# A change to a kernel

A Trainium2 kernel in raw Bass. Each change is traced through the code before it is run; then its result is given, and at the end why.

## The inputs

The reference program's inputs, by name, type and shape:

~~~text
x: float32 [4, 256, 256]
ctx_1024: float32 [4, 256, 128]
g_xattn: float32 [1]
g_ffn: float32 [1]
L0_xattn_in_proj_w: float32 [256, 128]
L0_xattn_conv_w: float32 [256, 4]
L0_xattn_conv_b: float32 [256]
L0_xattn_x_proj_w: float32 [40, 256]
L0_xattn_dt_proj_w: float32 [256, 8]
L0_xattn_dt_proj_b: float32 [256]
L0_xattn_A_log: float32 [256, 16]
L0_xattn_D: float32 [256]
L0_ffn_gate_w: float32 [256, 8]
L0_ffn_gate_b: float32 [8]
L0_ffn_expert_w: float32 [8, 256, 256]
L0_ffn_expert_b: float32 [8, 256]
~~~

## The kernel

This version passes the check below. Parts that the changes do not touch are left out, as marked.

~~~python
from contextlib import ExitStack
import concourse.bass as bass
from concourse import mybir
F32 = mybir.dt.float32
BF16 = mybir.dt.bfloat16
U32 = mybir.dt.uint32
ALU = mybir.AluOpType
ACT = mybir.ActivationFunctionType
P = 128
NB = 4
L = 256
DC = 4
DI = 256
DM = 128
NS = 16
DR = 8
NE = 8
H = DI // P
STRIP = 32
NJ = P // STRIP
GC = P // NS
NK = STRIP // GC
SB = H * NK
STEPS = NB * SB
NT = L // P
XD = DR + 2 * P
BANK = 512
JB = BANK // L
NU = NJ // JB
PARTS = 3
EPS = 1e-5
RESET = 1.0e30
A_LEAST = 1e-27
PAIR = 2
UNITS = NT * NE
RING = 4
DIRECT = 3
SUM_LAG = 3
COLS = {}
_at = 0
for _name, _n in (("conv_w", H * DC), ("conv_b", H), ("dt_b", H), ("a_log", H * NK * NJ), ("d", H), ("g", 2),
                  ("gate_b", NE), ("gate_w", 2 * NE), ("iota", NE), ("power", NB * H)):
    COLS[_name] = slice(_at, _at + _n)
    _at += _n
NCOLS = _at
PREPARE = (("dt_lo", -13), ("b_rep", -13), ("c_rep", -12), ("dt0", -12), ("dt1", -11), ("soft", -10), ("delta", -9),
           ("high", -8), ("rest", -8), ("mid", -6), ("low", -6))
PREPARE_1 = (("dt_lo", 0), ("b_rep", 0), ("c_rep", 0), ("dt0", 1), ("dt1", 1), ("soft", 1), ("delta", 2),
             ("high", 2), ("rest", 2), ("mid", 4), ("low", 4))
FINISH = (("gate", 2), ("residual", 3), ("normalize", 5), ("choose", 6))
UNITS_FROM = 6
UNITS_PER_STEP = 3
def extra(b, unit):
    tile, e = divmod(unit, NE)
    return {NE // 2 - 1: [("fold", b, tile)], NE - 1: [("combine", b, tile)]}.get(e, [])
def schedule():
    at = [[] for _ in range(STEPS + 1)]
    for b in range(1, NB):
        for name, step in PREPARE_1 if b == 1 else PREPARE:
            at[(0 if b == 1 else SB * b) + step].append((name, b))
    for b in range(NB - 1):
        for name, step in FINISH:
            at[min(SB * (b + 1) + step, STEPS)].append((name, b))
    left = []
    for b in range(NB - 1):
        step = SB * (b + 1) + UNITS_FROM
        for unit in range(UNITS):
            here = [("expert", b, unit)] + extra(b, unit)
            if step < STEPS:
                at[step] += here
                step += unit % UNITS_PER_STEP == UNITS_PER_STEP - 1
            else:
                left += here
    b = NB - 1
    tail = at[STEPS]
    tail.append(("gate", b))
    for name, ahead in (("residual", 3), ("normalize", 4), ("choose", 4)):
        tail += left[:ahead] + [(name, b)]
        left = left[ahead:]
    tail += left
    for unit in range(UNITS):
        tail += [("expert", b, unit)] + extra(b, unit)
    return at
SCHEDULE = schedule()
def flamingo_block(nc, ctxt, inpt, xpt, dtwt, vecs, ident_in, pick_in, gather_in, direct_in, x_in, ew_in, eb_in, out):
    es = ExitStack()
    with es:
        def sb(name, shape, dt=F32):
            return es.enter_context(nc.sbuf_tensor(name, shape, dt))
        def pb(name, shape):
            return es.enter_context(nc.psum_tensor(name, shape, F32))
        def sem(name):
            return es.enter_context(nc.semaphore(name))
        turn = nc.dram_tensor("turn", (NB, PARTS * 2 * H, P, L), BF16).ap()
# ... lines 95 to 103 left out
        xs = sb("xs", [P, NB, H, L])
        ew = sb("ew", [P, 2, NE * DI])
        eb = sb("eb", [P, NE * DI // P])
        a_exp = sb("a_exp", [P, H * NK * NJ])
        a_neg = sb("a_neg", [P, H * NK * NJ])
        tanh_g = sb("tanh_g", [P, 2])
        half_tanh = sb("half_tanh", [P, 1])
        gate_z = sb("gate_z", [P, NB, H, L])
        stats = sb("stats", [P, NB * H, 6])
        moments = sb("moments", [P, NB * H, 2])
        var_eps = sb("var_eps", [P, NB * H])
        rstd = sb("rstd", [P, NB * H])
        neg_mean_rstd = sb("neg_mean_rstd", [P, NB * H])
        ebp = sb("ebp", [P, PARTS, NE * DI // P], BF16)
        eb_rest = sb("eb_rest", [P, NE * DI // P])
        eb_rows = sb("eb_rows", [PARTS, NE * DI], BF16)
        ones = sb("ones", [PARTS, P], BF16)
        conv = sb("conv", [P, H, NB * L])
        u = sb("u", [P, NB, H, L])
        dt_lo = sb("dt_lo", [DR, 2, L])
        b_rep = sb("b_rep", [P, 3, L])
        c_rep = sb("c_rep", [P, 3, L])
# ... lines 126 to 138 left out
        yd = sb("yd", [P, H, L])
        yz = sb("yz", [P, H, L])
# ... lines 141 to 159 left out
        ld_ctx = [sem(f"ld_ctx{q}") for q in range(NB // PAIR)]
        ld_w, ld_xp, ld_vec, ld_sel, ld_x = sem("ld_w"), sem("ld_xp"), sem("ld_vec"), sem("ld_sel"), sem("ld_x")
        ld_direct = sem("ld_direct")
        ld_eb, ld_ew, eb_moved = sem("ld_eb"), sem("ld_ew"), sem("eb_moved")
        turned_out, turned_in, stored = sem("turned_out"), sem("turned_in"), sem("stored")
        ones_made, eb_split = sem("ones_made"), sem("eb_split")
        z_vars, z_rstd, z_bias, z_gated = sem("z_vars"), sem("z_rstd"), sem("z_bias"), sem("z_gated")
        tanh_done, a_exped, a_made = sem("tanh_done"), sem("a_exped"), sem("a_made")
        in_ready, tap_done, conv_done, u_done = sem("in_ready"), sem("tap_done"), sem("conv_done"), sem("u_done")
        sp_abs_done, sp_exped, sp_lned = sem("sp_abs_done"), sem("sp_exped"), sem("sp_lned")
        vals_done, high_done, rest_done, mid_done, low_done = (
            sem("vals_done"), sem("high_done"), sem("rest_done"), sem("mid_done"), sem("low_done"))
        work_ready = sem("work_ready")
        work_free = [sem(f"work_free{s}") for s in range(2)]
        delta_ready, du_ready, dbu_done, da_ready = (
            sem("delta_ready"), sem("du_ready"), sem("dbu_done"), sem("da_ready"))
        scanned, scaled, summed, y_read = sem("scanned"), sem("scaled"), sem("summed"), sem("y_read")
        yz_done, x1_vars, x1_rstd, xn_done = sem("yz_done"), sem("x1_vars"), sem("x1_rstd"), sem("xn_done")
        masks_done, folded, res_done = sem("masks_done"), sem("folded"), sem("res_done")
        dve_step = sem("dve_step")
        def in_bank(q, h):
            return (delta_ps[:, 0, :], delta_ps[:, 1, :], du_ps[:, 0, :], du_ps[:, 1, :])[q * H + h]
        def v(name, i=None):
            s = vec[:, COLS[name]]
            return s if i is None else s[:, i:i + 1]
        all_tasks = [("dt_lo", 0), ("b_rep", 0), ("c_rep", 0), ("dt0", 0), ("dt1", 0)]
        all_tasks += [task for tasks in SCHEDULE for task in tasks]
        order = {}
        def enlist(*item):
            order[item] = len(order)
        for task in all_tasks:
            kind, b = task[0], task[1]
# ... lines 192 to 201 left out
            elif kind == "expert":
                enlist(*task)
        def open_slot(pe, *item):
            k = order[item]
            if k >= 2:
                pe.wait_ge(work_free[k % 2], k // 2)
            return work[:, k % 2, 0:L]
        def await_slot(eng, *item):
            eng.wait_ge(work_ready, order[item] + 1)
            return work[:, order[item] % 2, 0:L]
        def await_read(eng, *item):
            k = order[item]
            eng.wait_ge(work_free[k % 2], k // 2 + 1)
        def free_of(*item):
            return work_free[order[item] % 2]
        def fold(eng, alu, b, t):
            s = (b * NT + t) % 2
            for e in (NE // 2 - 2, NE // 2 - 1):
                await_read(eng, "expert", b, t * NE + e)
            alu.tensor_tensor(relus[:, s, 0:2 * DI], relus[:, s, 0:2 * DI], relus[:, s, 2 * DI:4 * DI],
                              ALU.add).then_inc(folded, 1)
        block = es.enter_context(nc.Block())
        @block.sync
        def _(sp):
# ... lines 226 to 235 left out
            def turn_parts(b):
# ... lines 237 to 242 left out
                if b >= 2:
                    sp.wait_ge(delta_ready, NU * SB * (b - 1))
                    sp.wait_ge(du_ready, NU * SB * (b - 1))
                for part in range(PARTS):
                    source = turn[b, part * 2 * H:(part + 1) * 2 * H].rearrange("vh (j c) l -> c (vh j) l", c=STRIP)
                    sp.dma_start(stack[part * STRIP:(part + 1) * STRIP, b % 2].rearrange("c v n l -> c (v n) l"),
                                 source).then_inc(turned_in, 16)
            def store(b, t):
                sp.wait_ge(res_done, b * NT + t + 1)
                sp.dma_start(out[b, t * P:(t + 1) * P, :], x1[:, b, t, :]).then_inc(stored, 16)
# ... lines 253 to 266 left out
        def _(pool):
            nc.gpsimd.memset(ones[:], 1.0).then_inc(ones_made, 1)
            pool.wait_ge(ld_eb, 16)
            nc.gpsimd.tensor_copy(ebp[:, 0, :], eb[:]).then_inc(eb_split, 1)
            pool.wait_ge(eb_split, 1)
            nc.gpsimd.tensor_tensor(eb_rest[:], eb[:], ebp[:, 0, :], ALU.subtract).then_inc(eb_split, 1)
            pool.wait_ge(eb_split, 2)
            nc.gpsimd.tensor_copy(ebp[:, 1, :], eb_rest[:]).then_inc(eb_split, 1)
            pool.wait_ge(eb_split, 3)
            nc.gpsimd.tensor_tensor(eb[:], eb_rest[:], ebp[:, 1, :], ALU.subtract).then_inc(eb_split, 1)
            pool.wait_ge(eb_split, 4)
            nc.gpsimd.tensor_copy(ebp[:, 2, :], eb[:]).then_inc(eb_split, 1)
            pool.wait_ge(ld_vec, 16)
            pool.wait_ge(z_vars, 1)
            nc.gpsimd.tensor_tensor(rstd[:], var_eps[:], v("power"), ALU.pow).then_inc(z_rstd, 1)
            def rest(b):
                pool.wait_ge(high_done, b + 1)
                if b:
                    pool.wait_ge(mid_done, b)
                nc.gpsimd.tensor_tensor(vals_rest[:], vals[:], parts[:, b % 2, 0], ALU.subtract).then_inc(rest_done, 1)
            def low(b):
                pool.wait_ge(mid_done, b + 1)
                nc.gpsimd.tensor_tensor(parts[:, b % 2, 2], vals_rest[:], parts[:, b % 2, 1], ALU.subtract).then_inc(low_done, 1)
            def power(b):
                pool.wait_ge(x1_vars, b + 1)
                nc.gpsimd.tensor_tensor(rstd2[:, b, :], var_eps2[:, b, :], v("power")[:, 0:NT],
                                        ALU.pow).then_inc(x1_rstd, 1)
            def fold_here(b, t):
                if b < NB - 1:
                    fold(pool, nc.gpsimd, b, t)
            run = {"rest": rest, "low": low, "residual": power, "fold": fold_here}
            rest(0)
            low(0)
            for i in range(STEPS):
                b = i // SB
                pool.wait_ge(scanned, NU * (i + 1))
                if i >= RING:
                    pool.wait_ge(summed, i - RING + 1)
                c_wide = c_rep[:, b % 3, :].rearrange("p (a l) -> p a l", a=1).broadcast_to([P, NJ, L])
                nc.gpsimd.tensor_tensor(scaled_state[:, i % RING], state[:, i % RING, :].rearrange("p (j l) -> p j l", j=NJ),
                                        c_wide, ALU.mult).then_inc(scaled, 1)
                for task in SCHEDULE[i]:
                    if task[0] in run:
# ... lines 310 to 312 left out
                    run[task[0]](*task[1:])
        @block.scalar
        def _(act):
            act.dma_start(vec[:], vecs).then_inc(ld_vec, 16)
            act.dma_start(xs[:], x_in.rearrange("b (h p) l -> p (b h) l", p=P)).then_inc(ld_x, 16)
            act.dma_start(eb[:], eb_in).then_inc(ld_eb, 16)
            act.wait_ge(ld_vec, 16)
            nc.scalar.activation(tanh_g[:], v("g"), ACT.Tanh).then_inc(tanh_done, 1)
            def activate_u(q):
                cols = slice(q * PAIR * L, (q + 1) * PAIR * L)
                for h in range(H):
                    act.wait_ge(in_ready, H * q + h + 1)
                    nc.scalar.activation(conv[:, h, cols], in_bank(q, h), ACT.Identity, bias=v("conv_b", h),
                                         scale=v("conv_w", h * DC + DC - 1)).then_inc(tap_done, 1)
                for h in range(H):
                    act.wait_ge(conv_done, H * q + h + 1)
                    nc.scalar.activation(u[:, q * PAIR:(q + 1) * PAIR, h, :],
                                         conv[:, h, cols].rearrange("p (b l) -> p b l", b=PAIR),
                                         ACT.Silu).then_inc(u_done, 1)
            activate_u(0)
            act.wait_ge(z_bias, 1)
            for b in range(NB):
                for h in range(H):
                    t = b * H + h
                    nc.scalar.activation(gate_z[:, b, h, :], xs[:, b, h, :], ACT.Silu, scale=rstd[:, t:t + 1],
                                         bias=neg_mean_rstd[:, t:t + 1]).then_inc(z_gated, 1)
            activate_u(1)
            nc.scalar.preload_act_table_set("natural_log_exp_and_others")
            nc.scalar.activation(a_exp[:], v("a_log"), ACT.Exp).then_inc(a_exped, 1)
            def copy_rep(name, rep, b):
                if b >= 3:
                    act.wait_ge(dbu_done, NU * SB * (b - 2))
                    act.wait_ge(scaled, SB * (b - 2))
                ps = await_slot(act, name, b)
                nc.scalar.activation(rep[:, b % 3, :], ps, ACT.Copy).then_inc(free_of(name, b), 1)
            def soften(h, b):
                ps = await_slot(act, f"dt{h}", b)
                if b:
                    act.wait_ge(vals_done, b)
                nc.scalar.activation(sp_abs[:, h, :], ps, ACT.Abs, bias=v("dt_b", h)).then_inc(sp_abs_done, 1)
                nc.scalar.activation(sp_relu[:, h, :], ps, ACT.Relu, bias=v("dt_b", h)).then_inc(
                    free_of(f"dt{h}", b), 1)
            def soft(b):
                act.wait_ge(sp_abs_done, H * (b + 1))
                nc.scalar.activation(sp_exp[:], sp_abs[:], ACT.Exp, scale=-1.0).then_inc(sp_exped, 1)
                act.wait_ge(sp_exped, b + 1)
                nc.scalar.activation(sp_ln[:], sp_exp[:], ACT.Ln, bias=1.0).then_inc(sp_lned, 1)
            def high(b):
                act.wait_ge(vals_done, b + 1)
                if b >= 2:
                    act.wait_ge(turned_out, 16 * (b - 1))
                nc.scalar.activation(parts[:, b % 2, 0], vals[:], ACT.Copy).then_inc(high_done, 1)
            def mid(b):
                act.wait_ge(rest_done, b + 1)
                nc.scalar.activation(parts[:, b % 2, 1], vals_rest[:], ACT.Copy).then_inc(mid_done, 1)
            def copy_xnt(b):
                for t in range(NT):
                    ps = await_slot(act, "xt", b, t)
                    nc.scalar.activation(xnt[:, b, t], ps.rearrange("p (k c) -> p k c", k=2), ACT.Copy).then_inc(
                        free_of("xt", b, t), 1)
            def expert(b, unit):
                tile, e = b * NT + unit // NE, unit % NE
                if e == 0:
                    act.wait_ge(masks_done, b + 1)
                    if tile >= 2:
                        act.wait_ge(res_done, tile - 1)
                ps = await_slot(act, "expert", b, unit)
                nc.scalar.activation(relus[:, tile % 2, e * DI:(e + 1) * DI], ps, ACT.Relu,
                                     scale=mask[:, b, unit // NE, e:e + 1]).then_inc(free_of("expert", b, unit), 1)
            run = {"b_rep": lambda b: copy_rep("b_rep", b_rep, b), "c_rep": lambda b: copy_rep("c_rep", c_rep, b),
                   "dt0": lambda b: soften(0, b), "dt1": lambda b: soften(1, b), "soft": soft, "high": high,
                   "mid": mid, "normalize": copy_xnt, "expert": expert}
            for name in ("b_rep", "c_rep", "dt0", "dt1", "soft", "high", "mid"):
                run[name](0)
            act.wait_ge(a_made, 1)
            for i in range(STEPS):
                for m in range(NU * i, NU * i + NU):
                    act.wait_ge(delta_ready, m + 1)
                    for j in range(JB):
                        at = m % (NU * SB) * JB + j
                        strip = delta_ps[:, m % 3, j * L:(j + 1) * L]
                        ins = nc.scalar.activation(strip, strip, ACT.Exp, scale=a_neg[:, at:at + 1])
                    ins.then_inc(da_ready, 1)
                for task in SCHEDULE[i]:
                    if task[0] in run:
# ... lines 398 to 402 left out
        def _(dve):
            steps = [0]
            def link(ins):
                steps[0] += 1
                ins.then_inc(dve_step, 1)
                dve.wait_ge(dve_step, steps[0])
            def convolve(q):
                cols = slice(q * PAIR * L, (q + 1) * PAIR * L)
                step_of = [0] * H
                for lag in range(1, DC):
                    for h in range(H):
                        ps = in_bank(q, h).rearrange("p (b l) -> p b l", b=PAIR)
                        acc = conv[:, h, cols].rearrange("p (b l) -> p b l", b=PAIR)
                        if lag == 1:
                            dve.wait_ge(tap_done, H * q + h + 1)
                        else:
                            dve.wait_ge(dve_step, step_of[h])
                        ins = nc.vector.scalar_tensor_tensor(
                            out=acc[:, :, lag:], in0=ps[:, :, :L - lag], scalar=v("conv_w", h * DC + DC - 1 - lag),
                            in1=acc[:, :, lag:], op0=ALU.mult, op1=ALU.add)
                        if lag < DC - 1:
                            steps[0] += 1
                            step_of[h] = steps[0]
                            ins.then_inc(dve_step, 1)
                        else:
                            ins.then_inc(conv_done, 1)
            convolve(0)
            dve.wait_ge(ld_x, 16)
            for t in range(NB * H):
                last = nc.vector.bn_stats(stats[:, t, :], xs[:, t // H, t % H, :])
            link(last)
            for t in range(NB * H):
                last = nc.vector.bn_aggr(moments[:, t, :], stats[:, t, :])
            link(last)
            nc.vector.tensor_scalar(var_eps[:], moments[:, :, 1], EPS, None, ALU.add).then_inc(z_vars, 1)
            dve.wait_ge(z_rstd, 1)
            nc.vector.scalar_tensor_tensor(out=neg_mean_rstd[:], in0=moments[:, :, 0], scalar=-1.0, in1=rstd[:],
                                           op0=ALU.mult, op1=ALU.mult).then_inc(z_bias, 1)
            convolve(1)
            dve.wait_ge(a_exped, 1)
            nc.vector.tensor_scalar(a_neg[:], a_exp[:], A_LEAST, -1.0, ALU.max, ALU.mult).then_inc(a_made, 1)
            dve.wait_ge(tanh_done, 1)
            link(nc.vector.tensor_scalar(half_tanh[:], tanh_g[:, 1:2], 0.5, None, ALU.mult))
            def copy_dt_lo(b):
                ps = await_slot(dve, "dt_lo", b)
                nc.vector.tensor_copy(dt_lo[:, b % 2, :], ps[0:DR, :]).then_inc(free_of("dt_lo", b), 1)
            def delta(b):
                dve.wait_ge(sp_exped, b + 1)
                link(nc.vector.tensor_scalar(sp_rest[:], sp_exp[:], 1.0, -1.0, ALU.add, ALU.add))
                link(nc.vector.tensor_tensor(sp_fix[:], sp_exp[:], sp_rest[:], ALU.subtract))
                dve.wait_ge(sp_lned, b + 1)
                link(nc.vector.tensor_tensor(sp_rest[:], sp_ln[:], sp_fix[:], ALU.add))
                if b:
                    dve.wait_ge(rest_done, b)
                if b == 1:
                    dve.wait_ge(delta_ready, NU * DIRECT)
                link(nc.vector.tensor_tensor(vals[:, 0], sp_relu[:], sp_rest[:], ALU.add))
                dve.wait_ge(u_done, H * (b // PAIR + 1))
                link(nc.vector.tensor_tensor(vals[:, 1], vals[:, 0], u[:, b], ALU.mult))
                nc.vector.memset(vals[:, 0, :, 0:1], RESET).then_inc(vals_done, 1)
            def make_dbu(m):
                b = m // (NU * SB)
                dve.wait_ge(du_ready, m + 1)
                if m % (NU * SB) == 0:
                    await_read(dve, "b_rep", b)
                if m >= 3:
                    dve.wait_ge(scanned, m - 2)
                b_wide = b_rep[:, b % 3, :].rearrange("p (a l) -> p a l", a=1).broadcast_to([P, JB, L])
                nc.vector.tensor_tensor(dbu[:, m % 3, :].rearrange("p (j l) -> p j l", j=JB),
                                        du_ps[:, m % 2, :].rearrange("p (j l) -> p j l", j=JB), b_wide,
                                        ALU.mult).then_inc(dbu_done, 1)
            def scan(m):
                dve.wait_ge(dbu_done, m + 1)
                dve.wait_ge(da_ready, m + 1)
                if m % NU == 0 and m >= NU * RING:
                    dve.wait_ge(scaled, m // NU - RING + 1)
                cols = slice(m % NU * BANK, (m % NU + 1) * BANK)
                nc.vector.tensor_tensor_scan(state[:, m // NU % RING, cols], delta_ps[:, m % 3, :], dbu[:, m % 3, :],
                                             0.0, ALU.mult, ALU.add).then_inc(scanned, 1)
            def gate(b):
                dve.wait_ge(summed, (b + 1) * SB)
                for h in range(H):
                    ins = nc.vector.scalar_tensor_tensor(out=yd[:, h, :], in0=u[:, b, h, :], scalar=v("d", h),
                                                         in1=y_ps[:, h, :], op0=ALU.mult, op1=ALU.add)
                ins.then_inc(y_read, 1)
                dve.wait_ge(y_read, b + 1)
                dve.wait_ge(z_gated, H * (b + 1))
                nc.vector.tensor_tensor(yz[:], yd[:], gate_z[:, b], ALU.mult).then_inc(yz_done, 1)
            def residual(b):
                for t in range(NT):
                    ps = await_slot(dve, "yt", b, t)
                    nc.vector.scalar_tensor_tensor(out=x1[:, b, t, :], in0=ps, scalar=tanh_g[:, 0:1],
                                                   in1=xs[:, b, t, :], op0=ALU.mult,
                                                   op1=ALU.add).then_inc(free_of("yt", b, t), 1)
                for t in range(NT):
                    await_read(dve, "yt", b, t)
                    last = nc.vector.bn_stats(stats2[:, b, t, :], x1[:, b, t, :])
                link(last)
                for t in range(NT):
                    last = nc.vector.bn_aggr(moments2[:, b, t, :], stats2[:, b, t, :])
                link(last)
                nc.vector.tensor_scalar(var_eps2[:, b, :], moments2[:, b, :, 1], EPS, None, ALU.add).then_inc(
                    x1_vars, 1)
            def normalize(b):
                dve.wait_ge(x1_rstd, b + 1)
                for t in range(NT):
                    if b:
                        await_read(dve, "xt", b - 1, t)
                    nc.vector.tensor_scalar(xn[:, t, :], x1[:, b, t, :], moments2[:, b, t, 0:1], rstd2[:, b, t:t + 1],
                                            ALU.subtract, ALU.mult).then_inc(xn_done, 1)
            def choose(b):
                ps = await_slot(dve, "logits", b)
                gate_b = v("gate_b").rearrange("p (a e) -> p a e", a=1).broadcast_to([P, NT, NE])
                nc.vector.tensor_tensor(logits[:], ps[:, 0:NT * NE].rearrange("p (t e) -> p t e", t=NT), gate_b,
                                        ALU.add).then_inc(free_of("logits", b), 1)
                await_read(dve, "logits", b)
                for t in range(NT):
# ... lines 520 to 529 left out
                link(last)
                nc.vector.tensor_tensor(mask[:, b], mask0[:], mask1[:], ALU.add).then_inc(masks_done, 1)
            def fold_here(b, t):
                if b == NB - 1:
                    fold(dve, nc.vector, b, t)
            def combine(b, t):
                s = (b * NT + t) % 2
                for e in (NE - 2, NE - 1):
                    await_read(dve, "expert", b, t * NE + e)
                link(nc.vector.tensor_tensor(relus[:, s, 4 * DI:6 * DI], relus[:, s, 4 * DI:6 * DI],
                                             relus[:, s, 6 * DI:8 * DI], ALU.add))
                dve.wait_ge(folded, b * NT + t + 1)
                link(nc.vector.tensor_tensor(relus[:, s, 0:2 * DI], relus[:, s, 0:2 * DI],
                                             relus[:, s, 4 * DI:6 * DI], ALU.add))
                link(nc.vector.tensor_tensor(relus[:, s, 0:DI], relus[:, s, 0:DI], relus[:, s, DI:2 * DI], ALU.add))
                nc.vector.scalar_tensor_tensor(out=x1[:, b, t, :], in0=relus[:, s, 0:DI], scalar=half_tanh[:, 0:1],
                                               in1=x1[:, b, t, :], op0=ALU.mult, op1=ALU.add).then_inc(res_done, 1)
            run = {"dt_lo": copy_dt_lo, "delta": delta, "gate": gate, "residual": residual, "normalize": normalize,
                   "choose": choose, "fold": fold_here,
                   "combine": combine}
            copy_dt_lo(0)
            delta(0)
            make_dbu(0)
            for i in range(STEPS):
                for m in range(NU * i, NU * i + NU):
                    if m + 1 < NU * STEPS:
                        make_dbu(m + 1)
# ... lines 557 to 564 left out
        def _(pe):
            pe.wait_ge(ld_w, 16)
            for q in range(NB // PAIR):
                pe.wait_ge(ld_ctx[q], 16)
                for h in range(H):
                    nc.tensor.matmul(in_bank(q, h), w_in[:, h * P:(h + 1) * P],
                                     ctx[:, q * PAIR * L:(q + 1) * PAIR * L], start=True,
                                     stop=True).then_inc(in_ready, 1)
            def project_u(name, cols, b):
                pe.wait_ge(u_done, H * (b // PAIR + 1))
                ps = open_slot(pe, name, b)
                for h in range(H):
                    ins = nc.tensor.matmul(ps[0:cols.stop - cols.start, :], w_xp[:, h, cols], u[:, b, h, :],
                                           start=(h == 0), stop=(h == H - 1))
                ins.then_inc(work_ready, 1)
            def project_dt(h, b):
                await_read(pe, "dt_lo", b)
                ps = open_slot(pe, f"dt{h}", b)
                nc.tensor.matmul(ps, w_dt[:, h * P:(h + 1) * P], dt_lo[:, b % 2, :], start=True,
                                 stop=True).then_inc(work_ready, 1)
            def spread_into(m, bank, which):
                b, s = divmod(m // NU, SB)
                h, k = divmod(s, NK)
                j = m % NU * JB
                if m >= NU * DIRECT:
                    return nc.tensor.matmul(bank, spread[:, k, :], stack[:, b % 2, which, h * NJ + j:h * NJ + j + JB, :],
                                            start=True, stop=True)
                for n in range(JB):
                    ins = nc.tensor.matmul(bank[:, n * L:(n + 1) * L], direct[:, k, j + n, :], vals[:, which, h, :],
                                           start=True, stop=True)
                return ins
            def spread_unit(m):
                b = m // (NU * SB)
                if m == 0:
                    pe.wait_ge(ld_direct, 16)
                    pe.wait_ge(conv_done, H * NB // PAIR)
                    pe.wait_ge(vals_done, 1)
                if m == NU * DIRECT:
                    pe.wait_ge(ld_sel, 48)
                if m == (NU * SB * b if b else NU * DIRECT):
                    pe.wait_ge(turned_in, 16 * PARTS * (b + 1))
                if m >= 2:
                    pe.wait_ge(dbu_done, m - 1)
                spread_into(m, du_ps[:, m % 2, :], 1).then_inc(du_ready, 1)
                if m >= 3:
                    pe.wait_ge(scanned, m - 2)
                spread_into(m, delta_ps[:, m % 3, :], 0).then_inc(delta_ready, 1)
            def sum_states(i):
                b, s = divmod(i, SB)
                h, k = divmod(s, NK)
                pe.wait_ge(scaled, i + 1)
                if s == 0 and b:
                    pe.wait_ge(y_read, b)
                for j in range(NJ):
                    ins = nc.tensor.matmul(y_ps[j * STRIP:(j + 1) * STRIP, h, :], gather[:, k, :],
                                           scaled_state[:, i % RING, j, :], start=(k == 0), stop=(k == NK - 1))
                ins.then_inc(summed, 1)
            def turn_y(b):
                pe.wait_ge(yz_done, b + 1)
                for t in range(NT):
                    ps = open_slot(pe, "yt", b, t)
                    for h in range(H):
                        ins = nc.tensor.transpose(ps[:, h * P:(h + 1) * P], yz[:, h, t * P:(t + 1) * P], ident[:])
                    ins.then_inc(work_ready, 1)
            def turn_xn(b):
                for t in range(NT):
                    pe.wait_ge(xn_done, b * NT + t + 1)
                    ps = open_slot(pe, "xt", b, t)
                    for k in range(2):
                        ins = nc.tensor.transpose(ps[:, k * P:(k + 1) * P], xn[:, t, k * P:(k + 1) * P], ident[:])
                    ins.then_inc(work_ready, 1)
            def choose(b):
                for t in range(NT):
                    await_read(pe, "xt", b, t)
                ps = open_slot(pe, "logits", b)
                gate_w = v("gate_w").rearrange("p (k e) -> p k e", k=2)
                for t in range(NT):
                    for k in range(2):
                        ins = nc.tensor.matmul(ps[:, t * NE:(t + 1) * NE], xnt[:, b, t, k, :], gate_w[:, k, :],
                                               start=(k == 0), stop=(k == 1))
                ins.then_inc(work_ready, 1)
            def expert(b, unit):
                t, e = divmod(unit, NE)
                cols = slice(e * DI, (e + 1) * DI)
                if b == 0 and unit == 0:
                    pe.wait_ge(ld_ew, 16)
                    pe.wait_ge(eb_moved, 16 * PARTS)
                    pe.wait_ge(ones_made, 1)
                ps = open_slot(pe, "expert", b, unit)
                nc.tensor.matmul(ps, ones[:], eb_rows[:, cols], start=True, stop=False)
                for k in range(2):
                    ins = nc.tensor.matmul(ps, xnt[:, b, t, k, :], ew[:, k, cols], start=False, stop=(k == 1))
                ins.then_inc(work_ready, 1)
            run = {"dt_lo": lambda b: project_u("dt_lo", slice(0, DR), b),
                   "b_rep": lambda b: project_u("b_rep", slice(DR, DR + P), b),
                   "c_rep": lambda b: project_u("c_rep", slice(DR + P, DR + 2 * P), b),
                   "dt0": lambda b: project_dt(0, b), "dt1": lambda b: project_dt(1, b),
                   "residual": turn_y, "normalize": turn_xn, "choose": choose, "expert": expert}
            pe.wait_ge(ld_xp, 32)
            for name in ("dt_lo", "b_rep", "c_rep", "dt0", "dt1"):
                run[name](0)
            spread_unit(0)
            spread_unit(1)
            for i in range(STEPS):
                beside = [task for task in SCHEDULE[i] if task[0] in run]
                for n in range(NU):
# ... lines 671 to 681 left out
def kernel(x, ctx_1024, g_xattn, g_ffn, L0_xattn_in_proj_w, L0_xattn_conv_w, L0_xattn_conv_b, L0_xattn_x_proj_w,
# ... lines 683 to 688 left out
    def halves(a):
        a = np.asarray(a).reshape(H, P, -1)
        return a.transpose(1, 0, 2).reshape(P, -1)
    def rows(a):
        return np.broadcast_to(np.asarray(a).reshape(1, -1), (P, np.asarray(a).size))
    a_log = np.asarray(L0_xattn_A_log).reshape(H, NJ, NK, GC, NS).transpose(3, 4, 0, 2, 1).reshape(P, H * NK * NJ)
# ... lines 695 to 704 left out
    xp = np.concatenate([xp[:DR], np.tile(xp[DR:DR + NS], (GC, 1)), np.tile(xp[DR + NS:], (GC, 1))], axis=0)
    arrays = {
# ... lines 707 to 712 left out
        "pick_in": np.tile(choice, (PARTS, 1, 1)).astype(ml_dtypes.bfloat16),
# ... lines 714 to 722 left out
    aps = {k: nc.dram_tensor(k, a.shape, mybir.dt.from_np(a.dtype), kind="ExternalInput").ap()
           for k, a in arrays.items()}
    out = nc.dram_tensor("out", (NB, L, DI), F32, kind="ExternalOutput").ap()
# ... lines 726 to 728 left out
~~~

## The check

Each version is built for the chip and then run in the instruction-level simulator with its race detector on. The run must end, and the outputs must be finite and agree with the reference within bounds. A version can fail by a data race, a semaphore race, a deadlock, NaN or inf, wrong values, a read of memory that it has not written, or a refusal by the build. The simulator fills memory that was never written with NaN and refuses most reads of bytes that still belong to an earlier tile. The race detector takes semaphore waits and drains, with what follows from them, as order. Queue order serves between TensorE's matmuls and transposes, except in the row-tile case below; on another engine it does not order a compute instruction's write after an earlier compute instruction's read, whatever the distance. It also counts as data races, when nothing orders them, two engines on one PSUM bank and 32-partition quadrant, reads included; two matmuls from different row tiles of one tiling mode into one bank and quadrant; and two Pool instructions in which different Q7 cores both read or both write the same 16 partitions, the cores being counted from each operand's start partition. A wait on an engine's compute instruction covers its earlier compute instructions. Most reads of SBUF or PSUM bytes last written under another tensor's name are refused, padding included.

## Change 1, to the kernel above

~~~diff
--- before.py
+++ after.py
@@ -43,10 +43,13 @@
     COLS[_name] = slice(_at, _at + _n)
     _at += _n
 NCOLS = _at
+FIRST = ("dt_lo", "b_rep", "dt0", "dt1", "c_rep")
 PREPARE = (("dt_lo", -13), ("b_rep", -13), ("c_rep", -12), ("dt0", -12), ("dt1", -11), ("soft", -10), ("delta", -9),
            ("high", -8), ("rest", -8), ("mid", -6), ("low", -6))
 PREPARE_1 = (("dt_lo", 0), ("b_rep", 0), ("c_rep", 0), ("dt0", 1), ("dt1", 1), ("soft", 1), ("delta", 2),
              ("high", 2), ("rest", 2), ("mid", 4), ("low", 4))
+U_AT = -15
+Z_AT = (("z_moments", 1), ("z_exp", 3), ("z", 5))
 FINISH = (("gate", 2), ("residual", 3), ("normalize", 5), ("choose", 6))
 UNITS_FROM = 6
 UNITS_PER_STEP = 3
@@ -55,9 +58,14 @@
     return {NE // 2 - 1: [("fold", b, tile)], NE - 1: [("combine", b, tile)]}.get(e, [])
 def schedule():
     at = [[] for _ in range(STEPS + 1)]
+    for b in range(PAIR, NB):
+        at[SB * b + U_AT].append(("u", b))
     for b in range(1, NB):
         for name, step in PREPARE_1 if b == 1 else PREPARE:
             at[(0 if b == 1 else SB * b) + step].append((name, b))
+    for b in range(NB):
+        for name, step in Z_AT:
+            at[SB * b + step].append((name, b))
     for b in range(NB - 1):
         for name, step in FINISH:
             at[min(SB * (b + 1) + step, STEPS)].append((name, b))
@@ -108,11 +116,13 @@
         a_neg = sb("a_neg", [P, H * NK * NJ])
         tanh_g = sb("tanh_g", [P, 2])
         half_tanh = sb("half_tanh", [P, 1])
-        gate_z = sb("gate_z", [P, NB, H, L])
+        gate_z = sb("gate_z", [P, 2, H, L])
+        z_norm = sb("z_norm", [P, H, L])
         stats = sb("stats", [P, NB * H, 6])
         moments = sb("moments", [P, NB * H, 2])
         var_eps = sb("var_eps", [P, NB * H])
         rstd = sb("rstd", [P, NB * H])
+        neg_mean = sb("neg_mean", [P, NB * H])
         neg_mean_rstd = sb("neg_mean_rstd", [P, NB * H])
         ebp = sb("ebp", [P, PARTS, NE * DI // P], BF16)
         eb_rest = sb("eb_rest", [P, NE * DI // P])
@@ -163,9 +173,11 @@
         ld_eb, ld_ew, eb_moved = sem("ld_eb"), sem("ld_ew"), sem("eb_moved")
         turned_out, turned_in, stored = sem("turned_out"), sem("turned_in"), sem("stored")
         ones_made, eb_split = sem("ones_made"), sem("eb_split")
-        z_vars, z_rstd, z_bias, z_gated = sem("z_vars"), sem("z_rstd"), sem("z_bias"), sem("z_gated")
+        z_vars, z_rstd, z_bias = sem("z_vars"), sem("z_rstd"), sem("z_bias")
+        z_normed, z_exped, z_plus_one, z_gated = sem("z_normed"), sem("z_exped"), sem("z_plus_one"), sem("z_gated")
         tanh_done, a_exped, a_made = sem("tanh_done"), sem("a_exped"), sem("a_made")
-        in_ready, tap_done, conv_done, u_done = sem("in_ready"), sem("tap_done"), sem("conv_done"), sem("u_done")
+        in_ready, tap_done, conv_done = sem("in_ready"), sem("tap_done"), sem("conv_done")
+        u_exped, u_done = sem("u_exped"), sem("u_done")
         sp_abs_done, sp_exped, sp_lned = sem("sp_abs_done"), sem("sp_exped"), sem("sp_lned")
         vals_done, high_done, rest_done, mid_done, low_done = (
             sem("vals_done"), sem("high_done"), sem("rest_done"), sem("mid_done"), sem("low_done"))
@@ -182,7 +194,7 @@
         def v(name, i=None):
             s = vec[:, COLS[name]]
             return s if i is None else s[:, i:i + 1]
-        all_tasks = [("dt_lo", 0), ("b_rep", 0), ("c_rep", 0), ("dt0", 0), ("dt1", 0)]
+        all_tasks = [(name, 0) for name in FIRST]
         all_tasks += [task for tasks in SCHEDULE for task in tasks]
         order = {}
         def enlist(*item):
@@ -277,8 +289,6 @@
             pool.wait_ge(eb_split, 4)
             nc.gpsimd.tensor_copy(ebp[:, 2, :], eb[:]).then_inc(eb_split, 1)
             pool.wait_ge(ld_vec, 16)
-            pool.wait_ge(z_vars, 1)
-            nc.gpsimd.tensor_tensor(rstd[:], var_eps[:], v("power"), ALU.pow).then_inc(z_rstd, 1)
             def rest(b):
                 pool.wait_ge(high_done, b + 1)
                 if b:
@@ -287,6 +297,18 @@
             def low(b):
                 pool.wait_ge(mid_done, b + 1)
                 nc.gpsimd.tensor_tensor(parts[:, b % 2, 2], vals_rest[:], parts[:, b % 2, 1], ALU.subtract).then_inc(low_done, 1)
+            def z_moments(b):
+                pool.wait_ge(z_vars, b + 1)
+                cols = slice(b * H, (b + 1) * H)
+                nc.gpsimd.tensor_tensor(rstd[:, cols], var_eps[:, cols], v("power")[:, 0:H], ALU.pow).then_inc(z_rstd, 1)
+                pool.wait_ge(z_rstd, b + 1)
+                nc.gpsimd.tensor_tensor(neg_mean_rstd[:, cols], neg_mean[:, cols], rstd[:, cols],
+                                        ALU.mult).then_inc(z_bias, 1)
+            def z(b):
+                pool.wait_ge(z_exped, b + 1)
+                nc.gpsimd.tensor_scalar(gate_z[:, b % 2], gate_z[:, b % 2], 1.0, None, ALU.add).then_inc(z_plus_one, 1)
+                pool.wait_ge(z_plus_one, b + 1)
+                nc.gpsimd.tensor_tensor(gate_z[:, b % 2], z_norm[:], gate_z[:, b % 2], ALU.divide).then_inc(z_gated, 1)
             def power(b):
                 pool.wait_ge(x1_vars, b + 1)
                 nc.gpsimd.tensor_tensor(rstd2[:, b, :], var_eps2[:, b, :], v("power")[:, 0:NT],
@@ -294,7 +316,7 @@
             def fold_here(b, t):
                 if b < NB - 1:
                     fold(pool, nc.gpsimd, b, t)
-            run = {"rest": rest, "low": low, "residual": power, "fold": fold_here}
+            run = {"z_moments": z_moments, "z": z, "rest": rest, "low": low, "residual": power, "fold": fold_here}
             rest(0)
             low(0)
             for i in range(STEPS):
@@ -316,29 +338,35 @@
             act.dma_start(vec[:], vecs).then_inc(ld_vec, 16)
             act.dma_start(xs[:], x_in.rearrange("b (h p) l -> p (b h) l", p=P)).then_inc(ld_x, 16)
             act.dma_start(eb[:], eb_in).then_inc(ld_eb, 16)
+            nc.scalar.preload_act_table_set("silu_and_others")
             act.wait_ge(ld_vec, 16)
             nc.scalar.activation(tanh_g[:], v("g"), ACT.Tanh).then_inc(tanh_done, 1)
-            def activate_u(q):
-                cols = slice(q * PAIR * L, (q + 1) * PAIR * L)
+            nc.scalar.preload_act_table_set("natural_log_exp_and_others")
+            nc.scalar.activation(a_exp[:], v("a_log"), ACT.Exp).then_inc(a_exped, 1)
+            for q in range(NB // PAIR):
                 for h in range(H):
                     act.wait_ge(in_ready, H * q + h + 1)
-                    nc.scalar.activation(conv[:, h, cols], in_bank(q, h), ACT.Identity, bias=v("conv_b", h),
-                                         scale=v("conv_w", h * DC + DC - 1)).then_inc(tap_done, 1)
-                for h in range(H):
-                    act.wait_ge(conv_done, H * q + h + 1)
-                    nc.scalar.activation(u[:, q * PAIR:(q + 1) * PAIR, h, :],
-                                         conv[:, h, cols].rearrange("p (b l) -> p b l", b=PAIR),
-                                         ACT.Silu).then_inc(u_done, 1)
-            activate_u(0)
-            act.wait_ge(z_bias, 1)
-            for b in range(NB):
+                    nc.scalar.activation(conv[:, h, q * PAIR * L:(q + 1) * PAIR * L], in_bank(q, h), ACT.Identity,
+                                         bias=v("conv_b", h), scale=v("conv_w", h * DC + DC - 1)).then_inc(tap_done, 1)
+            def exp_u(b):
+                act.wait_ge(conv_done, H * (b // PAIR + 1))
+                nc.scalar.activation(u[:, b], conv[:, :, b * L:(b + 1) * L], ACT.Exp, scale=-1.0).then_inc(u_exped, 1)
+            def exp_z(b):
+                act.wait_ge(z_bias, b + 1)
+                if b:
+                    act.wait_ge(z_gated, b)
+                if b >= 2:
+                    act.wait_ge(yz_done, b - 1)
                 for h in range(H):
                     t = b * H + h
-                    nc.scalar.activation(gate_z[:, b, h, :], xs[:, b, h, :], ACT.Silu, scale=rstd[:, t:t + 1],
-                                         bias=neg_mean_rstd[:, t:t + 1]).then_inc(z_gated, 1)
-            activate_u(1)
-            nc.scalar.preload_act_table_set("natural_log_exp_and_others")
-            nc.scalar.activation(a_exp[:], v("a_log"), ACT.Exp).then_inc(a_exped, 1)
+                    ins = nc.scalar.activation(z_norm[:, h, :], xs[:, b, h, :], ACT.Identity, scale=rstd[:, t:t + 1],
+                                               bias=neg_mean_rstd[:, t:t + 1])
+                ins.then_inc(z_normed, 1)
+                act.wait_ge(z_normed, b + 1)
+                nc.scalar.activation(gate_z[:, b % 2], z_norm[:], ACT.Exp, scale=-1.0).then_inc(z_exped, 1)
+            def copy_dt_lo(b):
+                ps = await_slot(act, "dt_lo", b)
+                nc.scalar.activation(dt_lo[:, b % 2, :], ps[0:DR, :], ACT.Copy).then_inc(free_of("dt_lo", b), 1)
             def copy_rep(name, rep, b):
                 if b >= 3:
                     act.wait_ge(dbu_done, NU * SB * (b - 2))
@@ -379,10 +407,12 @@
                 ps = await_slot(act, "expert", b, unit)
                 nc.scalar.activation(relus[:, tile % 2, e * DI:(e + 1) * DI], ps, ACT.Relu,
                                      scale=mask[:, b, unit // NE, e:e + 1]).then_inc(free_of("expert", b, unit), 1)
-            run = {"b_rep": lambda b: copy_rep("b_rep", b_rep, b), "c_rep": lambda b: copy_rep("c_rep", c_rep, b),
+            run = {"u": exp_u, "z_exp": exp_z, "dt_lo": copy_dt_lo, "b_rep": lambda b: copy_rep("b_rep", b_rep, b), "c_rep": lambda b: copy_rep("c_rep", c_rep, b),
                    "dt0": lambda b: soften(0, b), "dt1": lambda b: soften(1, b), "soft": soft, "high": high,
                    "mid": mid, "normalize": copy_xnt, "expert": expert}
-            for name in ("b_rep", "c_rep", "dt0", "dt1", "soft", "high", "mid"):
+            exp_u(0)
+            exp_u(1)
+            for name in ("dt_lo", "b_rep", "dt0", "dt1", "soft", "c_rep", "high", "mid"):
                 run[name](0)
             act.wait_ge(a_made, 1)
             for i in range(STEPS):
@@ -426,26 +456,23 @@
                             ins.then_inc(dve_step, 1)
                         else:
                             ins.then_inc(conv_done, 1)
-            convolve(0)
-            dve.wait_ge(ld_x, 16)
-            for t in range(NB * H):
-                last = nc.vector.bn_stats(stats[:, t, :], xs[:, t // H, t % H, :])
-            link(last)
-            for t in range(NB * H):
-                last = nc.vector.bn_aggr(moments[:, t, :], stats[:, t, :])
-            link(last)
-            nc.vector.tensor_scalar(var_eps[:], moments[:, :, 1], EPS, None, ALU.add).then_inc(z_vars, 1)
-            dve.wait_ge(z_rstd, 1)
-            nc.vector.scalar_tensor_tensor(out=neg_mean_rstd[:], in0=moments[:, :, 0], scalar=-1.0, in1=rstd[:],
-                                           op0=ALU.mult, op1=ALU.mult).then_inc(z_bias, 1)
-            convolve(1)
-            dve.wait_ge(a_exped, 1)
-            nc.vector.tensor_scalar(a_neg[:], a_exp[:], A_LEAST, -1.0, ALU.max, ALU.mult).then_inc(a_made, 1)
-            dve.wait_ge(tanh_done, 1)
-            link(nc.vector.tensor_scalar(half_tanh[:], tanh_g[:, 1:2], 0.5, None, ALU.mult))
-            def copy_dt_lo(b):
-                ps = await_slot(dve, "dt_lo", b)
-                nc.vector.tensor_copy(dt_lo[:, b % 2, :], ps[0:DR, :]).then_inc(free_of("dt_lo", b), 1)
+            def divide_u(b):
+                dve.wait_ge(u_exped, b + 1)
+                link(nc.vector.tensor_scalar(u[:, b], u[:, b], 1.0, None, ALU.add))
+                dve.wait_ge(conv_done, H * (b // PAIR + 1))
+                nc.vector.tensor_tensor(u[:, b], conv[:, :, b * L:(b + 1) * L], u[:, b], ALU.divide).then_inc(u_done, 1)
+            def z_moments(b):
+                if b == 0:
+                    dve.wait_ge(ld_x, 16)
+                cols = slice(b * H, (b + 1) * H)
+                for h in range(H):
+                    last = nc.vector.bn_stats(stats[:, b * H + h, :], xs[:, b, h, :])
+                link(last)
+                for h in range(H):
+                    last = nc.vector.bn_aggr(moments[:, b * H + h, :], stats[:, b * H + h, :])
+                link(last)
+                nc.vector.tensor_scalar(neg_mean[:, cols], moments[:, cols, 0], -1.0, None, ALU.mult)
+                nc.vector.tensor_scalar(var_eps[:, cols], moments[:, cols, 1], EPS, None, ALU.add).then_inc(z_vars, 1)
             def delta(b):
                 dve.wait_ge(sp_exped, b + 1)
                 link(nc.vector.tensor_scalar(sp_rest[:], sp_exp[:], 1.0, -1.0, ALU.add, ALU.add))
@@ -457,7 +484,7 @@
                 if b == 1:
                     dve.wait_ge(delta_ready, NU * DIRECT)
                 link(nc.vector.tensor_tensor(vals[:, 0], sp_relu[:], sp_rest[:], ALU.add))
-                dve.wait_ge(u_done, H * (b // PAIR + 1))
+                dve.wait_ge(u_done, b + 1)
                 link(nc.vector.tensor_tensor(vals[:, 1], vals[:, 0], u[:, b], ALU.mult))
                 nc.vector.memset(vals[:, 0, :, 0:1], RESET).then_inc(vals_done, 1)
             def make_dbu(m):
@@ -486,8 +513,8 @@
                                                          in1=y_ps[:, h, :], op0=ALU.mult, op1=ALU.add)
                 ins.then_inc(y_read, 1)
                 dve.wait_ge(y_read, b + 1)
-                dve.wait_ge(z_gated, H * (b + 1))
-                nc.vector.tensor_tensor(yz[:], yd[:], gate_z[:, b], ALU.mult).then_inc(yz_done, 1)
+                dve.wait_ge(z_gated, b + 1)
+                nc.vector.tensor_tensor(yz[:], yd[:], gate_z[:, b % 2], ALU.mult).then_inc(yz_done, 1)
             def residual(b):
                 for t in range(NT):
                     ps = await_slot(dve, "yt", b, t)
@@ -544,10 +571,17 @@
                 link(nc.vector.tensor_tensor(relus[:, s, 0:DI], relus[:, s, 0:DI], relus[:, s, DI:2 * DI], ALU.add))
                 nc.vector.scalar_tensor_tensor(out=x1[:, b, t, :], in0=relus[:, s, 0:DI], scalar=half_tanh[:, 0:1],
                                                in1=x1[:, b, t, :], op0=ALU.mult, op1=ALU.add).then_inc(res_done, 1)
-            run = {"dt_lo": copy_dt_lo, "delta": delta, "gate": gate, "residual": residual, "normalize": normalize,
+            run = {"u": divide_u, "z_moments": z_moments, "delta": delta, "gate": gate, "residual": residual, "normalize": normalize,
                    "choose": choose, "fold": fold_here,
                    "combine": combine}
-            copy_dt_lo(0)
+            convolve(0)
+            divide_u(0)
+            divide_u(1)
+            convolve(1)
+            dve.wait_ge(a_exped, 1)
+            nc.vector.tensor_scalar(a_neg[:], a_exp[:], A_LEAST, -1.0, ALU.max, ALU.mult).then_inc(a_made, 1)
+            dve.wait_ge(tanh_done, 1)
+            link(nc.vector.tensor_scalar(half_tanh[:], tanh_g[:, 1:2], 0.5, None, ALU.mult))
             delta(0)
             make_dbu(0)
             for i in range(STEPS):
@@ -571,7 +605,7 @@
                                      ctx[:, q * PAIR * L:(q + 1) * PAIR * L], start=True,
                                      stop=True).then_inc(in_ready, 1)
             def project_u(name, cols, b):
-                pe.wait_ge(u_done, H * (b // PAIR + 1))
+                pe.wait_ge(u_done, b + 1)
                 ps = open_slot(pe, name, b)
                 for h in range(H):
                     ins = nc.tensor.matmul(ps[0:cols.stop - cols.start, :], w_xp[:, h, cols], u[:, b, h, :],
@@ -661,7 +695,7 @@
                    "dt0": lambda b: project_dt(0, b), "dt1": lambda b: project_dt(1, b),
                    "residual": turn_y, "normalize": turn_xn, "choose": choose, "expert": expert}
             pe.wait_ge(ld_xp, 32)
-            for name in ("dt_lo", "b_rep", "c_rep", "dt0", "dt1"):
+            for name in FIRST:
                 run[name](0)
             spread_unit(0)
             spread_unit(1)
~~~

### Trace

1. The diff in order.
   - Constants: `FIRST`, `U_AT = -15`, `Z_AT`; `schedule()` adds `u`, `z_moments`, `z_exp` and `z` tasks.
   - Buffers: `gate_z` goes from NB to 2 slots; `z_norm` and `neg_mean` are new.
   - Semaphores: new `z_normed`, `z_exped`, `z_plus_one`, `u_exped`; `u_done` and `z_gated` now count once per b.
   - `all_tasks` follows `FIRST`.
   - Pool: the early pow goes; `z_moments` and `z` come.
   - ACT: Silu goes; `exp_u`, `exp_z` and `copy_dt_lo` come; the four taps run up front.
   - DVE: `divide_u` and `z_moments` come, `copy_dt_lo` goes.
   - PE: the `u_done` target changes and the start order is `FIRST`.

2. Numbers: GC=8, NK=4, SB=8, STEPS=32, NU=2, NT=2. `u` tasks: b=2 at step 1, b=3 at step 9. Z tasks: `z_moments` at 1, 9, 17, 25; `z_exp` at 3, 11, 19, 27; `z` at 5, 13, 21, 29. `gate` runs at 10, 18, 26 and in the tail. `dt_lo` for b=2 is at step 3 and for b=3 at step 11, both after their `u`. Every index lies inside `at`.

3. Space: `gate_z` falls from 8192 to 4096 bytes per partition, `z_norm` adds 2048, `neg_mean` adds 32. The total shrinks.

4. Can the taps run ahead? PE fills `delta_ps` 0 and 1, `du_ps` 0 and 1, four separate banks, with `in_ready` reaching 4. ACT reads bank (1,h) while DVE convolves q=0 in other banks. Within a bank, DVE's lag 1 waits `tap_done` of H*q+h+1, so ACT has left it. ACT writes `conv` columns 512:1024 while DVE works on 0:512. `spread_unit(0)` overwrites bank 0 only after `conv_done` 4, and DVE reached that through `tap_done` 4. No collision remains there.

5. The u chain. `exp_u(0)` waits `conv_done` 2 and writes `u[:, 0]`; `u_exped` = 1. `divide_u(0)` waits 1, adds in place under `link`, waits `conv_done` 2, then divides; `u_done` = 1. b=1 gives 2. DVE then enters `convolve(1)`, whose taps were issued on ACT before `exp_u(0)`, so there is no cycle. `exp_u(2)` waits `conv_done` 4, long met; `divide_u(2)` waits `u_exped` 3. `conv` is never rewritten in those columns and `u` has NB slots. `project_u` and `delta` wait `u_done` >= b+1. Only DVE increments `u_done`, only ACT `u_exped`. `u[:, b]` and `conv[:, :, b*L:(b+1)*L]` are both [128, 2, 256].

6. Does `FIRST` agree on every engine? Slots: dt_lo k=0, b_rep 1, dt0 2, dt1 3, c_rep 4. PE opens dt0 at `work_free[0]` >= 1 (freed by ACT's dt_lo copy), dt1 at `work_free[1]` >= 1 (b_rep), c_rep at `work_free[0]` >= 2 (dt0's Relu). ACT serves dt_lo, b_rep, dt0, dt1, `soft`, c_rep, which is the same order. `soft` waits `sp_abs_done` 2, both from its own earlier instructions. The tasks without a slot do not visibly enlist; the first branches of that loop are left out.

7. dt_lo on ACT: PE reads it after `await_read(pe, "dt_lo", b)`. The write for b=2 lands in slot 0, last read by dt1 of b=0. ACT's `await_slot` waits a later PE increment, which covers that matmul. Each slot's next user is admitted by the previous release, so increments of `work_free` from ACT, DVE and Pool-free tasks stay in slot order. A read of `c_rep` by Pool follows `scanned`, then `da_ready`, which ACT issues after c_rep's copy. That closes the later c_rep position.

8. z statistics. DVE waits `ld_x` at step 1, then bn_stats, `link`, bn_aggr, `link`, `neg_mean`, `var_eps` with `z_vars` b+1. `neg_mean` has no increment of its own, but a wait on the following DVE instruction covers it. Pool waits `z_vars`, makes `rstd`, waits `z_rstd` on itself, then writes `neg_mean_rstd`, `z_bias`. The Trainium skill's GPSIMD page warns only about cores reading another core's partitions; all operands here start at partition 0, and the wait is present anyway. ACT reads `xs` after `z_bias`, which reaches back to `ld_x`. `v("power")[:, 0:H]` is loaded under `ld_vec`, still awaited on Pool.

9. z buffers. Is `z_norm` overwritten too early? For b=1 ACT waits `z_gated` 1, the Pool division that last reads it; that also follows ACT's own Exp through `z_exped`. `gate_z` slot 0 is rewritten at b=2 after `yz_done` 1, the product of `gate(0)`. At b=3, slot 1 follows `yz_done` 2. Inside b: `z_normed` orders Exp after both Identity writes; `z_exped` orders the add; `z_plus_one` orders the division; `gate` waits `z_gated` b+1. All hazards have a named wait.

10. Deadlock by position. ACT at step 8b+3 waits Pool's step 8b+1, which needs scans of that step (ACT has already supplied `da_ready`) and `summed` 8b-2, from older work. ACT's `z_gated` wait looks back six steps; `yz_done` b-1 at step 19 needs DVE's step 10, at 27 its step 18. Pool at 8b+5 waits ACT at 8b+3. DVE at step 1 waits ACT's step 1 Exp, which depends on PE units and scans already queued ahead. The tail's `gate(3)` needs `z_gated` 4 from step 29. Every edge points to a position not later than itself. The PE interleave is partly left out, but it receives no new task kind.

11. Legality and tables. Pool works on SBUF only in `z`. The VectorE page names DIVIDE as an ALU operation; for Pool the Trainium skill does not say, beside the kernel's own pow there. ACT uses Exp, Ln, Identity, Copy, Abs and Relu after the preload of `natural_log_exp_and_others`; Exp and Ln are stated members and the ScalarE page puts the cheap functions in every set. Tanh under `silu_and_others` is not settled by the page, though the back end places a load before any activation that needs one.

12. Values: x / (1 + exp(-x)) equals silu. Overflow needs x below about -88; z is normalised, with 256 values per row, so it stays within 16. The error of exp, 165 ULP, is far below a plausible bound. `neg_mean * rstd` matches the removed expression.

13. Weighing: nothing fails on the printed lines. The riskiest new access is `exp_z` rewriting the two-slot `gate_z`, closed by `act.wait_ge(yz_done, b - 1)` together with `act.wait_ge(z_gated, b)`. Residual doubt lies in Pool's divide and the Tanh table preload. The forecast is a pass.

Verdict before the run: it passes the check (chance of passing: 83 in 100).

### Result

The version was refused by the build.

~~~text
AssertionError: tensor_tensor on nc.gpsimd: divide with in0 dt.float32, in1 dt.float32 and out dt.float32 has no Pool-engine datapath: with a floating-point out the Pool engine runs only pow, or add, subtract and mult on floating-point inputs (neuron-cc: NCC_IBIR766 "the Pool engine only supports pow/add/subtract/mult for float TensorTensor", or NCC_IXCG966 / NCC_IXCG083 when in0 is a 32- or 64-bit integer); use nc.vector.tensor_tensor
  line 760, in kernel: flamingo_block(nc, **aps, out=out)
  line 278, in flamingo_block: @block.gpsimd
  line 332, in _: run[task[0]](*task[1:])
  line 311, in z: nc.gpsimd.tensor_tensor(gate_z[:, b % 2], z_norm[:], gate_z[:, b % 2], ALU.divide).then_inc(z_gated, 1)
~~~

## Trying a fix

The build refuses the Pool `tensor_tensor` in `z`: `ALU.divide` with float32 inputs and output. The message allows Pool only pow, add, subtract and mult there. The change set this off with `nc.gpsimd.tensor_tensor(gate_z[:, b % 2], z_norm[:], gate_z[:, b % 2], ALU.divide)`; steps 11 and 13 left that operation as a doubt. The other printed Pool `tensor_tensor` calls use allowed operations, and `divide_u` is on `nc.vector`. This repair is to divide on VectorE after Pool's add and before `gate`. A same-step task could wait on Pool while Pool waits for that step's scans, should the left-out VectorE loop run tasks between them. Hence a separate task `z_gate` at offset 7: two steps after `z`, three before `gate`. It waits `z_plus_one` and keeps the `z_gated` increment.

~~~diff
--- before.py
+++ after.py
@@ -50,5 +50,5 @@
              ("high", 2), ("rest", 2), ("mid", 4), ("low", 4))
 U_AT = -15
-Z_AT = (("z_moments", 1), ("z_exp", 3), ("z", 5))
+Z_AT = (("z_moments", 1), ("z_exp", 3), ("z", 5), ("z_gate", 7))
 FINISH = (("gate", 2), ("residual", 3), ("normalize", 5), ("choose", 6))
 UNITS_FROM = 6
@@ -308,6 +308,4 @@
                 pool.wait_ge(z_exped, b + 1)
                 nc.gpsimd.tensor_scalar(gate_z[:, b % 2], gate_z[:, b % 2], 1.0, None, ALU.add).then_inc(z_plus_one, 1)
-                pool.wait_ge(z_plus_one, b + 1)
-                nc.gpsimd.tensor_tensor(gate_z[:, b % 2], z_norm[:], gate_z[:, b % 2], ALU.divide).then_inc(z_gated, 1)
             def power(b):
                 pool.wait_ge(x1_vars, b + 1)
@@ -507,4 +505,7 @@
                 nc.vector.tensor_tensor_scan(state[:, m // NU % RING, cols], delta_ps[:, m % 3, :], dbu[:, m % 3, :],
                                              0.0, ALU.mult, ALU.add).then_inc(scanned, 1)
+            def z_gate(b):
+                dve.wait_ge(z_plus_one, b + 1)
+                nc.vector.tensor_tensor(gate_z[:, b % 2], z_norm[:], gate_z[:, b % 2], ALU.divide).then_inc(z_gated, 1)
             def gate(b):
                 dve.wait_ge(summed, (b + 1) * SB)
@@ -572,5 +573,5 @@
                 nc.vector.scalar_tensor_tensor(out=x1[:, b, t, :], in0=relus[:, s, 0:DI], scalar=half_tanh[:, 0:1],
                                                in1=x1[:, b, t, :], op0=ALU.mult, op1=ALU.add).then_inc(res_done, 1)
-            run = {"u": divide_u, "z_moments": z_moments, "delta": delta, "gate": gate, "residual": residual, "normalize": normalize,
+            run = {"u": divide_u, "z_moments": z_moments, "z_gate": z_gate, "delta": delta, "gate": gate, "residual": residual, "normalize": normalize,
                    "choose": choose, "fold": fold_here,
                    "combine": combine}
~~~

Pool keeps the add that the build accepted, and VectorE divides at steps 7, 15, 23 and 31. `z_plus_one` orders the division; `z_gated` still protects `z_norm` and serves `gate`. ACT's wait at step 8b + 3 looks back to step 8b - 1, so no cycle appears. No space is added. The build stopped before the ACT and VectorE code, so the `silu_and_others` preload or another hidden refusal remains a risk. A pass is likely. Chance of passing: 80 in 100.

The patched version was refused by the build.

~~~text
DOES NOT COMPILE: (TensorTensor: I-807)Source Kernel "kernel:"File "kernel.py",line 461 [INTERNAL_ERROR] [NCC_IXCG966] Instruction engine check failed (DVE)
 6# 0x0000563E912C459B in bin/walrus_driver
[cut]
~~~

### A second try, on top of the first

The first try's cause holds and Pool's refusal is gone, but its patch fell short: it put another `ALU.divide` on VectorE, trusting `divide_u`, whose own fault the Pool refusal had hidden. The new message names a TensorTensor at line 461, engine check failed (DVE), NCC_IXCG966; its end is cut. The earlier numbering has Pool's division at 311 and, by the diff's headers, that of `divide_u` at 463; removing two Pool lines makes it 461. The change brought in that division, and `z_gate` repeats the slip. A repair needs the quotient without a two-tensor divide. VectorE's reciprocal, which the Trainium skill's page "ScalarE: Activation LUTs" recommends, followed by a multiply gives it. The reciprocal works in place and `link` orders it before the multiply; both places are mended.

~~~diff
--- before.py
+++ after.py
@@ -459,5 +459,6 @@
                 link(nc.vector.tensor_scalar(u[:, b], u[:, b], 1.0, None, ALU.add))
                 dve.wait_ge(conv_done, H * (b // PAIR + 1))
-                nc.vector.tensor_tensor(u[:, b], conv[:, :, b * L:(b + 1) * L], u[:, b], ALU.divide).then_inc(u_done, 1)
+                link(nc.vector.reciprocal(u[:, b], u[:, b]))
+                nc.vector.tensor_tensor(u[:, b], conv[:, :, b * L:(b + 1) * L], u[:, b], ALU.mult).then_inc(u_done, 1)
             def z_moments(b):
                 if b == 0:
@@ -507,5 +508,6 @@
             def z_gate(b):
                 dve.wait_ge(z_plus_one, b + 1)
-                nc.vector.tensor_tensor(gate_z[:, b % 2], z_norm[:], gate_z[:, b % 2], ALU.divide).then_inc(z_gated, 1)
+                link(nc.vector.reciprocal(gate_z[:, b % 2], gate_z[:, b % 2]))
+                nc.vector.tensor_tensor(gate_z[:, b % 2], z_norm[:], gate_z[:, b % 2], ALU.mult).then_inc(z_gated, 1)
             def gate(b):
                 dve.wait_ge(summed, (b + 1) * SB)
~~~

No two-tensor divide is left in the printed lines, and x times the reciprocal of 1 + exp(-x) is the same value but for rounding. Each reciprocal rewrites its operand after an ordered write, and `link` orders the multiply after it; no buffer or outside wait changes. That the new message comes from code generation suggests the kernel's Python ran through, preload names included. What remains open is a later build check or a race that no run has yet shown. Chance of passing: 84 in 100.

The patched version passed the check.

The pass confirms that no refusal remains and that the check accepts `z_gate` and both reciprocal–multiply pairs. No run tested either `reciprocal` hunk alone, or offset 7 against 5 or 6: that choice guards against an order of left-out VectorE lines, a guess. The first try's "three before `gate`" holds for b = 0 to 2; for b = 3, `z_gate` runs at step 31 and `gate` in the tail that follows it. The patched version was not run on a chip. The fault is cured. Given up is Pool's division; VectorE takes it, with one more instruction per quotient.

## Why change 1 failed

The build refuses two operations of the change on the engine that issues them. For Pool the rule comes from the first message, and it concerns a tensor_tensor with a floating-point output. The refusal comes while the Pool program is being built, before any semaphore or value matters.

The second rule is read from the runs. The back end refused the two-tensor divide of float32 operands on VectorE in `divide_u`, and the check passed once both quotients were a `reciprocal` and a multiply. The first message's advice to use `nc.vector.tensor_tensor` therefore does not hold for this divide.

Before the change neither rule was touched on the printed lines: `u` and `gate_z` came from ACT's `ACT.Silu`, and no printed tensor_tensor divided. Pool's add in `z` is a tensor_scalar, to which the first message does not speak; it stays in the patched version and builds.

On a chip. The build refuses this version, so no program exists and nothing reaches a chip.

The trace in hindsight. Step 11 went wrong. It reached the very operation, set "the kernel's own pow" beside it, and then let pow stand in for divide. Step 13 repeated the doubt, yet the forecast stayed a pass at 83. Its statement that nothing fails on the printed lines is false: the diff prints two lines that the build refuses.

The printed passing kernel gave a warning. Its Pool tensor_tensor calls use `ALU.subtract`, `ALU.pow`, `ALU.mult` and, in `fold`, `ALU.add`; `ALU.divide` appears nowhere in its printed lines, on Pool or on VectorE. That alone proves nothing, but it marks divide as the operation to question on both engines.

Step 11's remark that the VectorE page names DIVIDE carries nothing over to Pool, and it did not settle VectorE either: that page names it as a step inside `Reciprocal`. Step 5 followed the division in `divide_u` for order and shape without asking whether it builds. The first try made the same assumption.

Step 7's phrase "ACT, DVE and Pool-free tasks" is muddled: the printed `free_of` increments come from ACT and DVE. The synchronization steps were not what decided the case.

To carry over. When elementwise work moves to another engine, check each ALU operation against what that engine accepts for the operand dtypes: a float32 tensor_tensor divide is refused on Pool and on VectorE alike, and a reciprocal and a multiply on VectorE are one form of the quotient that passes.
